# A change to a kernel

A Trainium2 kernel in Tile. Each change is traced through the code before it is run; then its result is given, and at the end why.

## The inputs

From the reference program:

~~~python
kernel_name = 'mk_conv_attn_hybrid_d2_conv_nchw128_f0d9c6'
~~~

The reference program's inputs, by name, type and shape:

~~~text
x: float32 [4, 128, 64, 64]
L0_conv_Wq: float32 [64, 128]
L0_conv_sq: float32 [64]
L0_conv_bq: float32 [64]
L0_conv_Wk: float32 [64, 128]
L0_conv_sk: float32 [64]
L0_conv_bk: float32 [64]
L0_conv_Wvg: float32 [256, 128]
L0_conv_svg: float32 [256]
L0_conv_bvg: float32 [256]
L0_conv_Wp: float32 [128, 128]
L0_conv_sp: float32 [128]
L0_conv_bp: float32 [128]
L1_attn_W: float32 [128, 128]
L1_attn_b: float32 [128]
L1_ffn_W: float32 [128, 128]
L1_ffn_V: float32 [128, 128]
L1_ffn_gamma: float32 [128]
L1_ffn_beta: float32 [128]
~~~

## The kernel

This version passes the check below.

~~~python
from collections import deque
from contextlib import ExitStack
import concourse.bass as bass
import concourse.tile as tile
from concourse import mybir
from concourse.masks import make_identity
from concourse._compat import with_exitstack
F32 = mybir.dt.float32
I32 = mybir.dt.int32
AF = mybir.ActivationFunctionType
ALU = mybir.AluOpType
AX = mybir.AxisListType
PSUM = bass.MemoryType.PSUM
DRAM = bass.MemoryType.DRAM
P = 128
B, C, N = 4, 128, 4096
DQ = 64
SCALE = DQ ** -0.5
GROUP = 4
NT = N // P
EPS_GN, EPS_LN, EPS_BN = 1e-5, 1e-5, 1e-5
QB = 512
NB = N // QB
NQ = QB // P
PAIRS = NT // 2
LAG = 2
SHIFT = 48.0
L, W = 32, 16
G = N // L
GB = QB // L
DEN_LO, DEN_HI = 2.0**-60, 2.0**100
TOL = 2.0**-18
SQ, BQ, SK, BK, SG, BG, GAMMA, BETA = range(8)
@with_exitstack
def conv_attn_hybrid_kernel(
    ctx: ExitStack,
    tc: tile.TileContext,
    x: bass.AP,
    wts: bass.AP,
    cols: bass.AP,
    rows: bass.AP,
    out: bass.AP,
):
    nc = tc.nc
    const = ctx.enter_context(tc.tile_pool(name="const", bufs=1))
    dram = ctx.enter_context(tc.tile_pool(name="dram", bufs=1, space=DRAM))
    t_d = dram.tile([B, NB, P, NQ, C], F32, name="t_d")
    t2_d = dram.tile([B, C, N], F32, name="t2_d")
    wx_d = dram.tile([B, C, N], F32, name="wx_d")
    w = const.tile([P, 8 * P], F32, name="w")
    nc.sync.dma_start(w, wts)
    w_q, w_k, w_v, w_g, w_p, w_a, w_f, v_t = (w[:, bass.ts(i, P)] for i in range(8))
    par = const.tile([P, 8], F32, name="par")
    nc.sync.dma_start(par, cols)
    bpc = const.tile([P, 1], F32, name="bpc")
    nc.sync.dma_start(bpc, rows[3:4, :].rearrange("a p -> p a"))
    bc = const.tile([P, 4, P], F32, name="bc")
    for i in range(4):
        nc.sync.dma_start(bc[:, i, :], rows[i, :].partition_broadcast(P))
    def col(i):
        return par[:, i : i + 1]
    ident = const.tile([P, P], F32, name="ident")
    make_identity(nc, ident)
    gavg = const.tile([P, P], F32, name="gavg")
    nc.gpsimd.memset(gavg, 1.0 / GROUP)
    gview = gavg.rearrange("p (g c) -> p g c", c=GROUP)
    nc.gpsimd.affine_select(
        out=gview, in_=gview, compare_op=ALU.is_ge, fill=0.0, base=0,
        pattern=[[-GROUP, P // GROUP], [0, GROUP]], channel_multiplier=1,
    )
    nc.gpsimd.affine_select(
        out=gview, in_=gview, compare_op=ALU.is_ge, fill=0.0, base=GROUP - 1,
        pattern=[[GROUP, P // GROUP], [0, GROUP]], channel_multiplier=-1,
    )
    mhalf = const.tile([P, NQ], F32, name="mhalf")
    nc.gpsimd.memset(mhalf, -0.5)
    ones = const.tile([P, 1], F32, name="ones")
    nc.gpsimd.memset(ones, 1.0)
    shift = const.tile([P, 1], F32, name="shift")
    nc.gpsimd.memset(shift, -SHIFT)
    w_vs = const.tile([P, P], F32, name="w_vs")
    nc.vector.tensor_mul(w_vs, w_v, bc[:, 0, :])
    w_ps = const.tile([P, P], F32, name="w_ps")
    nc.vector.tensor_mul(w_ps, w_p, bc[:, 2, :])
    def inv_sqrt(dst, var, eps):
        n = dst.shape[1]
        nc.gpsimd.tensor_scalar(dst, var, eps, None, ALU.add)
        nc.gpsimd.tensor_tensor(dst, dst, mhalf[:, :n], ALU.pow)
    par_ok = const.tile([P, 4], F32, name="par_ok")
    fast(
        tc, x, out, t_d, t2_d,
        dict(q=w_q, k=w_k, vs=w_vs, g=w_g, ps=w_ps, a=w_a, f=w_f, vt=v_t),
        col, par, bpc, bc, ident, gavg, ones, shift, inv_sqrt, par_ok,
    )
    with ExitStack() as st:
        ps = st.enter_context(tc.tile_pool(name="ps_f", bufs=1, space=PSUM))
        bad = const.tile([1, 1], I32, name="bad")
        n_ok = ps.tile([1, 1], F32, tag="f", name="n_ok")
        nc.tensor.matmul(n_ok, lhsT=par_ok[:, 0:1], rhs=ones, start=True, stop=True)
        nc.vector.tensor_scalar(bad, n_ok, P - 0.5, None, ALU.is_lt)
    again = nc.values_load(bad[0:1, 0:1], min_val=0, max_val=1, skip_runtime_bounds_check_because="a comparison gives 0 or 1")
    with tc.If(again > 0):
        general(
            tc, x, out, t2_d, wx_d,
            (w_q, w_k, w_vs, w_g, w_ps, w_a, w_f, v_t),
            col, par, bc, ident, gavg, inv_sqrt,
        )
def fast(
    tc, x, out, t_d, t2_d, wt, col, par, bpc, bc, ident, gavg, ones, shift, inv_sqrt, par_ok
):
    nc = tc.nc
    keep_ctx = ExitStack()
    keep = keep_ctx.enter_context(tc.tile_pool(name="keep", bufs=1))
    wxs = keep.tile([P, L, B, G], F32, name="wxs")
    bn_st = keep.tile([P, B * NB, 6], F32, name="bn_st")
    den_all = keep.tile([P, 2 * B * NT], F32, name="den_all")
    with ExitStack() as st:
        big = st.enter_context(tc.tile_pool(name="big", bufs=1))
        ep = st.enter_context(tc.tile_pool(name="ep", bufs=5))
        accp = st.enter_context(tc.tile_pool(name="accp", bufs=1))
        work = st.enter_context(tc.tile_pool(name="work", bufs=1))
        stat = st.enter_context(tc.tile_pool(name="stat", bufs=4))
        ps_s = st.enter_context(tc.tile_pool(name="ps_s", bufs=3, space=PSUM))
        ps_o = st.enter_context(tc.tile_pool(name="ps_o", bufs=1, space=PSUM))
        ps_m = st.enter_context(tc.tile_pool(name="ps_m", bufs=1, space=PSUM))
        pending: deque = deque()
        def flush():
            while pending:
                pending.popleft()()
        def attention(score_mm, bias, scale, v, key_tile, finish):
            fifo: deque = deque()
            o = None
            def weigh():
                nonlocal o
                n, p, e, acc = fifo.popleft()
                if p == 0:
                    o = ps_o.tile([P, QB], F32, tag="o", name="o")
                for h in range(2):
                    nc.tensor.matmul(
                        o, lhsT=v[:, key_tile(p, h), :], rhs=e[:, h, :],
                        start=(p == 0 and h == 0), stop=(p == PAIRS - 1 and h == 1),
                    )
                if p == PAIRS - 1:
                    finish(n, o, acc)
            for n in range(NB):
                acc = first = None
                for p in range(PAIRS):
                    ps = ps_s.tile([P, 2, QB], F32, tag="s", name="ps")
                    for h in range(2):
                        lhsT, rhs = score_mm(n, p, h)
                        nc.tensor.matmul(ps[:, h, :], lhsT=lhsT, rhs=rhs, start=True, stop=True)
                    e = ep.tile([P, 2, QB], F32, tag="e", name="e")
                    if bias is None:
                        nc.scalar.activation(e, ps, AF.Exp, scale=scale)
                    else:
                        nc.scalar.activation(e, ps, AF.Exp, bias=bias, scale=scale)
                    if p == 0:
                        first = e
                    elif p == 1:
                        acc = accp.tile([P, 2, QB], F32, tag="acc", name="acc", bufs=2)
                        nc.vector.tensor_tensor(acc, first, e, ALU.add)
                    else:
                        nc.vector.tensor_tensor(acc, acc, e, ALU.add)
                    fifo.append((n, p, e, acc))
                    if len(fifo) > LAG:
                        weigh()
                    if p % 2 == 0 and pending:
                        pending.popleft()()
            while fifo:
                weigh()
        def denominators(acc, at, rinv):
            m = ps_m.tile([P, NQ], F32, tag="m", name="md")
            for j in range(NQ):
                for h in range(2):
                    nc.tensor.matmul(
                        m[:, j : j + 1], lhsT=acc[:, h, bass.ts(j, P)], rhs=ones,
                        start=(h == 0), stop=(h == 1),
                    )
            den = den_all[:, at : at + NQ]
            nc.vector.tensor_copy(den, m)
            nc.vector.reciprocal(rinv, den)
        def layernorm(src, dst):
            mv = stat.tile([P, NQ, 2], F32, tag="mv", name="mv")
            rstd = stat.tile([P, NQ], F32, tag="rstd", name="rstd")
            for j in range(NQ):
                s6 = stat.tile([P, 6], F32, tag="s6", name="s6")
                nc.vector.bn_stats(s6, src[:, j, :])
                nc.vector.bn_aggr(mv[:, j, :], s6)
            inv_sqrt(rstd, mv[:, :, 1], EPS_LN)
            for j in range(NQ):
                nc.vector.tensor_scalar(
                    dst[:, j, :], src[:, j, :], mv[:, j, 0:1], rstd[:, j : j + 1],
                    ALU.subtract, ALU.mult,
                )
        def group_norm(b):
            xg = big.tile([P, N], F32, tag="xg", name="xg")
            for i in range(4):
                nc.sync.dma_start(xg[:, bass.ts(i, N // 4)], x[b, :, bass.ts(i, N // 4)])
            mv = stat.tile([P, 2], F32, tag="gmv", name="gmv")
            dev = stat.tile([P, 3], F32, tag="gdev", name="gdev")
            s6 = stat.tile([P, 8, 6], F32, tag="gs6", name="gs6", bufs=1)
            for i in range(8):
                nc.vector.bn_stats(s6[:, i, :], xg[:, bass.ts(i, 512)])
            nc.vector.bn_aggr(mv, s6.rearrange("p a b -> p (a b)"))
            m = ps_m.tile([P, 1], F32, tag="m", name="gm")
            nc.tensor.matmul(m, lhsT=gavg, rhs=mv[:, 0:1], start=True, stop=True)
            nc.vector.tensor_copy(dev[:, 0:1], m)
            nc.vector.tensor_sub(dev[:, 1:2], mv[:, 0:1], dev[:, 0:1])
            nc.vector.scalar_tensor_tensor(
                dev[:, 1:2], dev[:, 1:2], dev[:, 1:2], mv[:, 1:2], ALU.mult, ALU.add
            )
            m = ps_m.tile([P, 1], F32, tag="m", name="gv")
            nc.tensor.matmul(m, lhsT=gavg, rhs=dev[:, 1:2], start=True, stop=True)
            nc.vector.tensor_copy(dev[:, 2:3], m)
            inv_sqrt(dev[:, 2:3], dev[:, 2:3], EPS_GN)
            for i in range(4):
                xs = xg[:, bass.ts(i, N // 4)]
                nc.vector.tensor_scalar(
                    xs, xs, dev[:, 0:1], dev[:, 2:3], ALU.subtract, ALU.mult
                )
            return xg
        def project(xg):
            q = big.tile([P, N], F32, tag="q", name="q")
            k = big.tile([P, N // 2], F32, tag="k", name="k")
            v = big.tile([P, NT, P], F32, tag="v", name="v")
            for ch in range(N // 512):
                cs = bass.ts(ch, 512)
                ps = ps_s.tile([P, 2, 512], F32, tag="s", name="pqk")
                nc.tensor.matmul(ps[:, 0, :], lhsT=wt["q"], rhs=xg[:, cs], start=True, stop=True)
                nc.tensor.matmul(ps[:, 1, :], lhsT=wt["k"], rhs=xg[:, cs], start=True, stop=True)
                nc.vector.tensor_scalar(
                    q[:, cs], ps[:, 0, :], col(SQ), col(BQ), ALU.mult, ALU.add
                )
                h = slice(0, DQ) if ch < 4 else slice(DQ, P)
                nc.vector.tensor_scalar(
                    k[h, bass.ts(ch % 4, 512)], ps[h, 1, :], par[h, SK : SK + 1],
                    par[h, BK : BK + 1], ALU.mult, ALU.add,
                )
                pv = ps_s.tile([P, 2, 512], F32, tag="s", name="pvg")
                for i in range(4):
                    nc.tensor.matmul(
                        pv[:, 0, bass.ts(i, P)], lhsT=xg[:, bass.ts(4 * ch + i, P)], rhs=wt["vs"],
                        start=True, stop=True,
                    )
                nc.tensor.matmul(pv[:, 1, :], lhsT=wt["g"], rhs=xg[:, cs], start=True, stop=True)
                vc = v[:, bass.ts(ch, 4), :]
                nc.vector.tensor_tensor(
                    vc, pv[:, 0, :].rearrange("p (i c) -> p i c", c=P),
                    bc[:, 1:2, :].to_broadcast([P, 4, P]), ALU.add,
                )
                nc.scalar.activation(vc, vc, AF.Sigmoid)
                nc.scalar.activation(
                    xg[:, cs], pv[:, 1, :], AF.Sigmoid, bias=col(BG), scale=col(SG)
                )
                if pending:
                    pending.popleft()()
            return q, k, v
        def layer0(b, gate, q, k, v):
            h = big.tile([P, NT, C], F32, tag="h", name="h")
            qt = big.tile([P, N], F32, tag="qt", name="qt")
            def score_mm(n, p, half):
                r = bass.ts(half, DQ)
                return k[r, bass.ts(p, P)], q[r, bass.ts(n, QB)]
            def key_tile(p, half):
                return p + half * PAIRS
            def finish(n, o, acc):
                cs, ts = bass.ts(n, QB), bass.ts(n, NQ)
                og = work.tile([P, QB], F32, tag="og", name="og")
                nc.vector.tensor_tensor(og, o, gate[:, cs], ALU.mult)
                rinv = stat.tile([P, NQ], F32, tag="rinv", name="rinv")
                xb = work.tile([P, QB], F32, tag="xb", name="xb", bufs=2)
                t = work.tile([P, NQ, C], F32, tag="t", name="t", bufs=2)
                ht = work.tile([P, QB], F32, tag="th", name="ht")
                nc.sync.dma_start(xb, x[b, :, cs])
                nc.gpsimd.tensor_scalar(xb, xb, bpc, None, ALU.add)
                def sums():
                    denominators(acc, b * NT + n * NQ, rinv)
                def residual():
                    m = ps_m.tile([P, NQ, P], F32, tag="m", name="mx")
                    for j in range(NQ):
                        nc.tensor.transpose(m[:, j, :], xb[:, bass.ts(j, P)], ident)
                    nc.scalar.copy(t, m)
                def tokens():
                    m = ps_m.tile([P, NQ, P], F32, tag="m", name="mt")
                    for j in range(NQ):
                        nc.tensor.matmul(
                            m[:, j, :], lhsT=og[:, bass.ts(j, P)], rhs=wt["ps"],
                            start=True, stop=True,
                        )
                    for j in range(NQ):
                        nc.vector.scalar_tensor_tensor(
                            t[:, j, :], m[:, j, :], rinv[:, j : j + 1], t[:, j, :],
                            ALU.mult, ALU.add,
                        )
                    nc.sync.dma_start(t_d[b, n], t)
                    layernorm(t, h[:, ts, :])
                def turn():
                    m = ps_m.tile([P, QB], F32, tag="m", name="mh")
                    for j in range(NQ):
                        nc.tensor.transpose(m[:, bass.ts(j, P)], h[:, n * NQ + j, :], ident)
                    nc.scalar.copy(ht, m)
                def queries():
                    m = ps_m.tile([P, QB], F32, tag="m", name="mq")
                    nc.tensor.matmul(m, lhsT=wt["a"], rhs=ht, start=True, stop=True)
                    nc.scalar.copy(qt[:, cs], m)
                pending.extend([sums, residual, tokens, turn, queries])
            attention(score_mm, None, SCALE, v, key_tile, finish)
            return h, qt
        def layer1(b, h, qt):
            def score_mm(n, p, half):
                return qt[:, bass.ts(2 * p + half, P)], qt[:, bass.ts(n, QB)]
            def key_tile(p, half):
                return 2 * p + half
            def finish(n, o, acc):
                cs = bass.ts(n, QB)
                og = work.tile([P, QB], F32, tag="og", name="oa")
                nc.vector.tensor_copy(og, o)
                rinv = stat.tile([P, NQ], F32, tag="rinv", name="rinv")
                t = work.tile([P, NQ, C], F32, tag="t", name="t1", bufs=2)
                h2 = work.tile([P, NQ, C], F32, tag="h2", name="h2")
                th = work.tile([P, QB], F32, tag="th", name="th")
                nc.sync.dma_start(t, t_d[b, n])
                def sums():
                    denominators(acc, (B + b) * NT + n * NQ, rinv)
                def tokens():
                    m = ps_m.tile([P, NQ, P], F32, tag="m", name="mt")
                    for j in range(NQ):
                        nc.tensor.transpose(m[:, j, :], og[:, bass.ts(j, P)], ident)
                    for j in range(NQ):
                        nc.vector.scalar_tensor_tensor(
                            t[:, j, :], m[:, j, :], rinv[:, j : j + 1], t[:, j, :],
                            ALU.mult, ALU.add,
                        )
                    layernorm(t, h2)
                def result():
                    m = ps_m.tile([P, QB], F32, tag="m", name="mr")
                    for j in range(NQ):
                        nc.tensor.transpose(m[:, bass.ts(j, P)], t[:, j, :], ident)
                    t2 = work.tile([P, QB], F32, tag="xb", name="t2", bufs=2)
                    nc.scalar.copy(t2, m)
                    nc.sync.dma_start(t2_d[b, :, cs], t2)
                def turn():
                    m = ps_m.tile([P, QB], F32, tag="m", name="mh")
                    for j in range(NQ):
                        nc.tensor.transpose(m[:, bass.ts(j, P)], h2[:, j, :], ident)
                    nc.scalar.copy(th, m)
                def inputs():
                    m = ps_m.tile([P, QB], F32, tag="m", name="mw")
                    nc.tensor.matmul(m, lhsT=wt["f"], rhs=th, start=True, stop=True)
                    nc.vector.bn_stats(bn_st[:, b * NB + n, :], m)
                    nc.vector.tensor_copy(
                        wxs[:, :, b, bass.ts(n, GB)], m.rearrange("p (g i) -> p i g", i=L)
                    )
                pending.extend([sums, tokens, result, turn, inputs])
            attention(score_mm, shift, 1.0, h, key_tile, finish)
        for b in range(B):
            xg = group_norm(b)
            q, k, v = project(xg)
            flush()
            h, qt = layer0(b, xg, q, k, v)
            flush()
            layer1(b, h, qt)
        flush()
        ok = stat.tile([P, 2, 2 * B * NT], F32, tag="ok", name="ok", bufs=1)
        nc.vector.tensor_scalar(ok[:, 0, :], den_all, DEN_LO, None, ALU.is_ge)
        nc.vector.tensor_scalar(ok[:, 1, :], den_all, DEN_HI, None, ALU.is_le)
        nc.vector.tensor_reduce(par_ok[:, 1:2], ok.rearrange("p a b -> p (a b)"), AX.X, ALU.min)
    with ExitStack() as st:
        scan = st.enter_context(tc.tile_pool(name="scan", bufs=1))
        ps_r = st.enter_context(tc.tile_pool(name="ps_r", bufs=3, space=PSUM))
        t2 = scan.tile([P, B, N], F32, name="t2s")
        for b in range(B):
            nc.sync.dma_start(t2[:, b, :], t2_d[b])
        y = scan.tile([P, L, B, G], F32, name="y")
        state = scan.tile([P, B, G + 1], F32, name="state")
        nc.gpsimd.memset(state[:, :, 0:1], 0.0)
        mv = scan.tile([P, 2], F32, name="bn_mv")
        nc.vector.bn_aggr(mv, bn_st.rearrange("p a b -> p (a b)"))
        gain = scan.tile([P, 1], F32, name="gain")
        inv_sqrt(gain, mv[:, 1:2], EPS_BN)
        nc.vector.tensor_mul(gain, gain, col(GAMMA))
        bias = scan.tile([P, 1], F32, name="bias")
        nc.vector.tensor_mul(bias, mv[:, 0:1], gain)
        nc.vector.tensor_sub(bias, col(BETA), bias)
        dgain = scan.tile([P, P], F32, name="dgain")
        nc.vector.tensor_scalar(dgain, ident, gain, None, ALU.mult)
        HB = B // 2
        prev = [None, None]
        def step(i, outs, befores, first):
            for s in range(2):
                bs = slice(s * HB, (s + 1) * HB)
                ps = ps_r.tile([P, HB, G], F32, tag=f"r{s}", name="ps_r")
                nc.tensor.matmul(
                    ps, lhsT=dgain, rhs=wxs[:, i, bs, :], start=True, stop=first,
                    skip_group_check=True,
                )
                if not first:
                    nc.tensor.matmul(
                        ps, lhsT=wt["vt"], rhs=befores(bs), start=False, stop=True,
                        skip_group_check=True,
                    )
                nc.scalar.activation(outs(bs), ps, AF.Sigmoid, bias=bias)
        for i in range(L - W, L):
            if i == L - 1:
                outs = lambda bs: state[:, bs, 1:]
            else:
                outs = lambda bs, i=i: y[:, i, bs, :]
            step(i, outs, lambda bs, i=i: y[:, i - 1, bs, :], i == L - W)
        for i in range(L):
            if i == 0:
                befores = lambda bs: state[:, bs, :G]
            else:
                befores = lambda bs, i=i: y[:, i - 1, bs, :]
            step(i, lambda bs, i=i: y[:, i, bs, :], befores, False)
            if i % 4 == 3:
                for b in range(B):
                    to = t2[:, b, :].rearrange("p (g i) -> p i g", i=L)[:, i - 3 : i + 1, :]
                    nc.vector.tensor_tensor(to, to, y[:, i - 3 : i + 1, b, :], ALU.add)
                    if i == L - 1:
                        nc.sync.dma_start(out[b], t2[:, b, :])
        gap = y[:, 0, :, : G - 1]
        nc.vector.tensor_sub(gap, state[:, :, 1:G], y[:, L - 1, :, : G - 1])
        nc.vector.tensor_mul(gap, gap, gap)
        nc.vector.tensor_scalar(gap, gap, TOL * TOL, None, ALU.is_le)
        nc.vector.tensor_reduce(par_ok[:, 2:3], gap, AX.XY, ALU.min)
        nc.vector.tensor_mul(par_ok[:, 0:1], par_ok[:, 1:2], par_ok[:, 2:3])
    keep_ctx.close()
def general(tc, x, out, t2_d, wx_d, weights, col, par, bc, ident, gavg, inv_sqrt):
    nc = tc.nc
    w_q, w_k, w_vs, w_g, w_ps, w_a, w_f, v_t = weights
    QB = 256
    NQ = QB // P
    NB = N // QB
    KC = 1024
    NC = N // KC
    CS = 256
    LS = 128
    ctx = ExitStack()
    keep = ctx.enter_context(tc.tile_pool(name="gkeep", bufs=1))
    bn_st = keep.tile([P, B * NB, 6], F32, name="gbn_st")
    with ExitStack() as st:
        big = st.enter_context(tc.tile_pool(name="g_big", bufs=1))
        pp = st.enter_context(tc.tile_pool(name="g_pp", bufs=14))
        ptp = st.enter_context(tc.tile_pool(name="g_ptp", bufs=3))
        work = st.enter_context(tc.tile_pool(name="g_work", bufs=2))
        stat = st.enter_context(tc.tile_pool(name="g_stat", bufs=8))
        ps_s = st.enter_context(tc.tile_pool(name="g_ps_s", bufs=2, space=PSUM))
        ps_t = st.enter_context(tc.tile_pool(name="g_ps_t", bufs=2, space=PSUM))
        ps_o = st.enter_context(tc.tile_pool(name="g_ps_o", bufs=1, space=PSUM))
        ps_m = st.enter_context(tc.tile_pool(name="g_ps_m", bufs=1, space=PSUM))
        pending: deque = deque()
        def pop():
            if pending:
                pending.popleft()()
        def flush():
            while pending:
                pop()
        def attention(score_mm, scale, v, key_tile, finish):
            def scores(n, s):
                mx = stat.tile([P, NC], F32, tag="mx", name="mx")
                ls = stat.tile([P, NC], F32, tag="ls", name="ls")
                chunks = []
                for c in range(NC):
                    ps = ps_s.tile([P, 2, 512], F32, tag="s", name="ps")
                    for half in range(2):
                        lhsT, rhs = score_mm(n * NQ + s, c, half)
                        nc.tensor.matmul(ps[:, half, :], lhsT=lhsT, rhs=rhs, start=True, stop=True)
                    p = pp.tile([P, KC], F32, tag="p", name="p")
                    nc.vector.tensor_scalar(
                        p, ps.rearrange("p a b -> p (a b)"), scale, None, ALU.mult, ALU.max,
                        accum_out=mx[:, c : c + 1],
                    )
                    chunks.append(p)
                    pop()
                nmax = stat.tile([P, 1], F32, tag="nmax", name="nmax")
                nc.vector.tensor_reduce(nmax, mx, AX.X, ALU.max, negate=True)
                for c in range(NC):
                    nc.scalar.activation(
                        chunks[c], chunks[c], AF.Exp, bias=nmax, accum_out=ls[:, c : c + 1]
                    )
                rinv = stat.tile([P, 1], F32, tag="rinv", name="rinv")
                nc.vector.tensor_reduce(rinv, ls, AX.X, ALU.add)
                nc.vector.reciprocal(rinv, rinv)
                return chunks, rinv
            def weigh(o, probs, s, alone):
                pairs = [(c, j) for c in (2 * s, 2 * s + 1) for j in range(0, KC // P, 2)]
                ready: deque = deque()
                def products():
                    c, j, pt = ready.popleft()
                    for i in range(2):
                        nc.tensor.matmul(
                            o, lhsT=v[:, key_tile(c, j + i), :], rhs=pt[:, i, :],
                            start=(c == 0 and j + i == 0),
                            stop=(c == NC - 1 and j + i == KC // P - 1),
                        )
                for m, (c, j) in enumerate(pairs):
                    tp = ps_t.tile([P, 2, QB], F32, tag="t", name="tp")
                    for i in range(2):
                        for q in range(NQ):
                            nc.tensor.transpose(
                                tp[:, i, bass.ts(q, P)], probs[q][c][:, bass.ts(j + i, P)], ident
                            )
                    pt = ptp.tile([P, 2, QB], F32, tag="pt", name="pt")
                    if m % 2:
                        nc.scalar.copy(pt, tp)
                    else:
                        nc.vector.tensor_copy(pt, tp)
                    ready.append((c, j, pt))
                    if len(ready) > 1:
                        products()
                    if alone and m % 3 == 2:
                        pop()
                while ready:
                    products()
            before = None
            for n in range(NB + 1):
                now = []
                for s in range(NQ):
                    if n < NB:
                        now.append(scores(n, s))
                    if before is not None:
                        if s == 0:
                            o = ps_o.tile([P, QB], F32, tag="o", name="o")
                        weigh(o, [b[0] for b in before], s, n == NB)
                if before is not None:
                    finish(n - 1, o, [b[1] for b in before])
                before = now
        def layernorm(src, dst):
            mv = stat.tile([P, NQ, 2], F32, tag="mv", name="mv")
            rstd = stat.tile([P, NQ], F32, tag="rstd", name="rstd")
            for j in range(NQ):
                s6 = stat.tile([P, 6], F32, tag="s6", name="s6")
                nc.vector.bn_stats(s6, src[:, j, :])
                nc.vector.bn_aggr(mv[:, j, :], s6)
            inv_sqrt(rstd, mv[:, :, 1], EPS_LN)
            for j in range(NQ):
                nc.vector.tensor_scalar(
                    dst[:, j, :], src[:, j, :], mv[:, j, 0:1], rstd[:, j : j + 1],
                    ALU.subtract, ALU.mult,
                )
        def group_norm(b):
            xb = big.tile([P, N], F32, tag="x", name="xb")
            for i in range(2):
                nc.sync.dma_start(xb[:, bass.ts(i, N // 2)], x[b, :, bass.ts(i, N // 2)])
            xg = big.tile([P, N], F32, tag="xg", name="xg")
            mv = stat.tile([P, 2], F32, tag="gmv", name="gmv")
            dev = stat.tile([P, 3], F32, tag="gdev", name="gdev")
            def stats():
                s6 = stat.tile([P, 8, 6], F32, tag="gs6", name="gs6", bufs=1)
                for i in range(8):
                    nc.vector.bn_stats(s6[:, i, :], xb[:, bass.ts(i, 512)])
                nc.vector.bn_aggr(mv, s6.rearrange("p a b -> p (a b)"))
            def mean():
                m = ps_m.tile([P, 1], F32, tag="m", name="gm")
                nc.tensor.matmul(m, lhsT=gavg, rhs=mv[:, 0:1], start=True, stop=True)
                nc.vector.tensor_copy(dev[:, 0:1], m)
                nc.vector.tensor_sub(dev[:, 1:2], mv[:, 0:1], dev[:, 0:1])
                nc.vector.scalar_tensor_tensor(
                    dev[:, 1:2], dev[:, 1:2], dev[:, 1:2], mv[:, 1:2], ALU.mult, ALU.add
                )
            def normalise():
                m = ps_m.tile([P, 1], F32, tag="m", name="gv")
                nc.tensor.matmul(m, lhsT=gavg, rhs=dev[:, 1:2], start=True, stop=True)
                nc.vector.tensor_copy(dev[:, 2:3], m)
                inv_sqrt(dev[:, 2:3], dev[:, 2:3], EPS_GN)
                nc.vector.tensor_scalar(
                    xg, xb, dev[:, 0:1], dev[:, 2:3], ALU.subtract, ALU.mult
                )
            return xb, xg, [stats, mean, normalise]
        def project(xg):
            q = big.tile([P, N], F32, tag="q", name="q")
            k = big.tile([P, N // 2], F32, tag="k", name="k")
            v = big.tile([P, NT, P], F32, tag="v", name="v")
            for ch in range(N // 512):
                cs = bass.ts(ch, 512)
                ps = ps_s.tile([P, 2, 512], F32, tag="s", name="pqk")
                nc.tensor.matmul(ps[:, 0, :], lhsT=w_q, rhs=xg[:, cs], start=True, stop=True)
                nc.tensor.matmul(ps[:, 1, :], lhsT=w_k, rhs=xg[:, cs], start=True, stop=True)
                nc.vector.tensor_scalar(
                    q[:, cs], ps[:, 0, :], col(SQ), col(BQ), ALU.mult, ALU.add
                )
                h = slice(0, DQ) if ch < 4 else slice(DQ, P)
                nc.vector.tensor_scalar(
                    k[h, bass.ts(ch % 4, 512)], ps[h, 1, :], par[h, SK : SK + 1],
                    par[h, BK : BK + 1], ALU.mult, ALU.add,
                )
                pv = ps_s.tile([P, 2, 512], F32, tag="s", name="pvg")
                for i in range(4):
                    nc.tensor.matmul(
                        pv[:, 0, bass.ts(i, P)], lhsT=xg[:, bass.ts(4 * ch + i, P)], rhs=w_vs,
                        start=True, stop=True,
                    )
                nc.tensor.matmul(pv[:, 1, :], lhsT=w_g, rhs=xg[:, cs], start=True, stop=True)
                vc = v[:, bass.ts(ch, 4), :]
                nc.vector.tensor_tensor(
                    vc, pv[:, 0, :].rearrange("p (i c) -> p i c", c=P),
                    bc[:, 1:2, :].to_broadcast([P, 4, P]), ALU.add,
                )
                nc.scalar.activation(vc, vc, AF.Sigmoid)
                nc.scalar.activation(
                    xg[:, cs], pv[:, 1, :], AF.Sigmoid, bias=col(BG), scale=col(SG)
                )
                pop()
            return q, k, v
        def layer0(xb, gate, q, k, v):
            t = big.tile([P, NT, C], F32, tag="t", name="t")
            h = big.tile([P, NT, C], F32, tag="h", name="h")
            qt = big.tile([P, N], F32, tag="qt", name="qt")
            def score_mm(i, c, half):
                r = bass.ts(half, DQ)
                return q[r, bass.ts(i, P)], k[r, bass.ts(c, 512)]
            def key_tile(c, j):
                return (c + 4 * (j // 4)) * 4 + j % 4
            def finish(n, o, rinv):
                cs, ts = bass.ts(n, QB), bass.ts(n, NQ)
                og = work.tile([P, QB], F32, tag="og", name="og")
                nc.vector.tensor_tensor(og, o, gate[:, cs], ALU.mult)
                def tokens():
                    m = ps_m.tile([P, 2 * NQ, P], F32, tag="m", name="mt")
                    for j in range(NQ):
                        nc.tensor.transpose(m[:, j, :], xb[:, bass.ts(n * NQ + j, P)], ident)
                    for j in range(NQ):
                        nc.tensor.matmul(
                            m[:, NQ + j, :], lhsT=og[:, bass.ts(j, P)], rhs=w_ps,
                            start=True, stop=True,
                        )
                    nc.vector.tensor_tensor(
                        t[:, ts, :], m[:, :NQ, :], bc[:, 3:4, :].to_broadcast([P, NQ, P]), ALU.add
                    )
                    for j in range(NQ):
                        tj = t[:, n * NQ + j, :]
                        nc.vector.scalar_tensor_tensor(
                            tj, m[:, NQ + j, :], rinv[j], tj, ALU.mult, ALU.add
                        )
                    layernorm(t[:, ts, :], h[:, ts, :])
                ht = work.tile([P, QB], F32, tag="ht", name="ht")
                def turn():
                    m = ps_m.tile([P, QB], F32, tag="m", name="mh")
                    for j in range(NQ):
                        nc.tensor.transpose(m[:, bass.ts(j, P)], h[:, n * NQ + j, :], ident)
                    nc.scalar.copy(ht, m)
                def queries():
                    m = ps_m.tile([P, QB], F32, tag="m", name="mq")
                    nc.tensor.matmul(m, lhsT=w_a, rhs=ht, start=True, stop=True)
                    nc.vector.tensor_copy(qt[:, cs], m)
                pending.extend([tokens, turn, queries])
            attention(score_mm, SCALE, v, key_tile, finish)
            return t, h, qt
        def layer1(b, t, h, qt):
            def score_mm(i, c, half):
                return qt[:, bass.ts(i, P)], qt[:, bass.ts(2 * c + half, 512)]
            def key_tile(c, j):
                return c * (KC // P) + j
            def finish(n, o, rinv):
                cs, ts = bass.ts(n, QB), bass.ts(n, NQ)
                og = work.tile([P, QB], F32, tag="og", name="oa")
                nc.vector.tensor_copy(og, o)
                h2 = work.tile([P, NQ, C], F32, tag="h2", name="h2")
                th = work.tile([P, 2, QB], F32, tag="th", name="th")
                def tokens():
                    m = ps_m.tile([P, NQ, P], F32, tag="m", name="mt")
                    for j in range(NQ):
                        nc.tensor.transpose(m[:, j, :], og[:, bass.ts(j, P)], ident)
                    for j in range(NQ):
                        tj = t[:, n * NQ + j, :]
                        nc.vector.scalar_tensor_tensor(
                            tj, m[:, j, :], rinv[j], tj, ALU.mult, ALU.add
                        )
                    layernorm(t[:, ts, :], h2)
                def turn():
                    m = ps_m.tile([P, 2, QB], F32, tag="m", name="mh")
                    for j in range(NQ):
                        nc.tensor.transpose(m[:, 0, bass.ts(j, P)], t[:, n * NQ + j, :], ident)
                        nc.tensor.transpose(m[:, 1, bass.ts(j, P)], h2[:, j, :], ident)
                    nc.scalar.copy(th, m)
                    nc.sync.dma_start(t2_d[b, :, cs], th[:, 0, :])
                def inputs():
                    m = ps_m.tile([P, QB], F32, tag="m", name="mw")
                    nc.tensor.matmul(m, lhsT=w_f, rhs=th[:, 1, :], start=True, stop=True)
                    wx = work.tile([P, QB], F32, tag="wx", name="wx")
                    nc.vector.tensor_copy(wx, m)
                    nc.vector.bn_stats(bn_st[:, b * NB + n, :], wx)
                    nc.sync.dma_start(wx_d[b, :, cs], wx)
                pending.extend([tokens, turn, inputs])
            attention(score_mm, 1.0, h, key_tile, finish)
        xb, xg, steps = group_norm(0)
        pending.extend(steps)
        flush()
        for b in range(B):
            q, k, v = project(xg)
            flush()
            t, h, qt = layer0(xb, xg, q, k, v)
            if b + 1 < B:
                xb, xg, steps = group_norm(b + 1)
                pending.extend(steps)
            layer1(b, t, h, qt)
        flush()
    scan = ctx.enter_context(tc.tile_pool(name="g_scan", bufs=2))
    ps_r = ctx.enter_context(tc.tile_pool(name="g_ps_r", bufs=2, space=PSUM))
    mv = keep.tile([P, 2], F32, name="gbn_mv")
    nc.vector.bn_aggr(mv, bn_st.rearrange("p a b -> p (a b)"))
    gain = keep.tile([P, 1], F32, name="ggain")
    inv_sqrt(gain, mv[:, 1:2], EPS_BN)
    nc.vector.tensor_mul(gain, gain, col(GAMMA))
    last = None
    for ck in range(N // CS):
        cs = bass.ts(ck, CS)
        wx = scan.tile([P, B, CS], F32, tag="wx", name="wxc")
        nc.sync.dma_start(wx, wx_d[:, :, cs].rearrange("b h n -> h b n"))
        t2 = scan.tile([P, B, CS], F32, tag="t2", name="t2c")
        nc.sync.dma_start(t2, t2_d[:, :, cs].rearrange("b h n -> h b n"))
        wn = scan.tile([P, CS, B], F32, tag="wn", name="wn")
        nc.vector.tensor_scalar(
            wn.rearrange("p n b -> p b n"), wx, mv[:, 0:1], gain, ALU.subtract, ALU.mult
        )
        nc.vector.tensor_scalar(wn, wn, col(BETA), None, ALU.add)
        y = scan.tile([P, CS, B], F32, tag="y", name="y")
        for part in range(CS // LS):
            ps = ps_r.tile([P, LS, B], F32, tag="r", name="ps_r")
            nc.tensor.matmul(
                ps, lhsT=ident, rhs=wn[:, bass.ts(part, LS), :], start=True, stop=False,
                skip_group_check=True,
            )
            for i in range(LS):
                if last is not None:
                    nc.tensor.matmul(
                        ps[:, i, :], lhsT=v_t, rhs=last, start=False, stop=(i == LS - 1),
                        skip_group_check=True,
                    )
                last = y[:, part * LS + i, :]
                nc.scalar.activation(last, ps[:, i, :], AF.Sigmoid)
        nc.vector.tensor_tensor(t2, t2, y.rearrange("p n b -> p b n"), ALU.add)
        nc.sync.dma_start(out[:, :, cs].rearrange("b h n -> h b n"), t2)
    ctx.close()
def kernel(**inputs):
    import numpy as _np
    import concourse.bacc as _bacc
    import concourse.tile as _tile
    from concourse import mybir as _mybir
    from concourse.bass_utils import run_bass_kernel_spmd as _run
    g = {k: _np.asarray(v) for k, v in inputs.items()}
    c0 = {k[len("L0_conv_"):]: v for k, v in g.items() if k.startswith("L0_conv_")}
    mid = c0["Wvg"].shape[0] // 2
    wts = _np.concatenate(
        [
            c0["Wq"].T, c0["Wq"].T, c0["Wk"].T, c0["Wk"].T,
            c0["Wvg"].T, c0["Wp"].T, g["L1_attn_W"], g["L1_ffn_W"].T, g["L1_ffn_V"].T,
        ],
        axis=1,
    )
    cols = _np.stack(
        [
            _np.concatenate([c0["sq"], c0["sq"]]), _np.concatenate([c0["bq"], c0["bq"]]),
            _np.concatenate([c0["sk"], c0["sk"]]), _np.concatenate([c0["bk"], c0["bk"]]),
            c0["svg"][mid:], c0["bvg"][mid:], g["L1_ffn_gamma"], g["L1_ffn_beta"],
        ],
        axis=1,
    )
    rows = _np.stack([c0["svg"][:mid], c0["bvg"][:mid], c0["sp"], c0["bp"]])
    shape = g["x"].shape
    given = {"x": g["x"].reshape(B, C, N), "wts": wts, "cols": cols, "rows": rows}
    nc = _bacc.Bacc("TRN2", target_bir_lowering=False, num_devices=1)
    arrays, args = {}, []
    for name, a in given.items():
        a = _np.ascontiguousarray(a)
        arrays[f"in_{name}_dram"] = a
        args.append(nc.dram_tensor(f"in_{name}_dram", a.shape, _mybir.dt.from_np(a.dtype), kind="ExternalInput").ap())
    args.append(nc.dram_tensor("out_0_dram", (B, C, N), F32, kind="ExternalOutput").ap())
    with _tile.TileContext(nc) as tc:
        conv_attn_hybrid_kernel(tc, *args)
    r = _run(nc, [arrays], core_ids=[0])
    return r.results[0]["out_0_dram"].reshape(shape)
~~~

## The check

Each version is built for the chip and then run in the instruction-level simulator with its race detector on. The run must end, and the outputs must be finite and agree with the reference within bounds. A version can fail by a data race, a semaphore race, a deadlock, NaN or inf, wrong values, a read of memory that it has not written, or a refusal by the build. The simulator fills memory that was never written with NaN and refuses most reads of bytes that still belong to an earlier tile. Tile gives a tile its slot at its first write; tiles of one tag take their slots in the order in which the code first writes them, while other ready work may be reordered; a deadlock over slots is found when the kernel is built. The race detector takes semaphore waits and drains, with what follows from them, as order. Queue order serves between TensorE's matmuls and transposes, except in the row-tile case below; on another engine it does not order a compute instruction's write after an earlier compute instruction's read, whatever the distance. It also counts as data races, when nothing orders them, two engines on one PSUM bank and 32-partition quadrant, reads included; two matmuls from different row tiles of one tiling mode into one bank and quadrant; and two Pool instructions in which different Q7 cores both read or both write the same 16 partitions, the cores being counted from each operand's start partition. A wait on an engine's compute instruction covers its earlier compute instructions. Most reads of SBUF or PSUM bytes last written under another tensor's name are refused, padding included.

## Change 1, to the kernel above

~~~diff
--- before.py
+++ after.py
@@ -120,8 +120,8 @@
         accp = st.enter_context(tc.tile_pool(name="accp", bufs=1))
         work = st.enter_context(tc.tile_pool(name="work", bufs=1))
         stat = st.enter_context(tc.tile_pool(name="stat", bufs=4))
-        ps_s = st.enter_context(tc.tile_pool(name="ps_s", bufs=3, space=PSUM))
-        ps_o = st.enter_context(tc.tile_pool(name="ps_o", bufs=1, space=PSUM))
+        ps_s = st.enter_context(tc.tile_pool(name="ps_s", bufs=2, space=PSUM))
+        ps_o = st.enter_context(tc.tile_pool(name="ps_o", bufs=3, space=PSUM))
         ps_m = st.enter_context(tc.tile_pool(name="ps_m", bufs=1, space=PSUM))
         pending: deque = deque()
         def flush():
@@ -307,25 +307,66 @@
             attention(score_mm, None, SCALE, v, key_tile, finish)
             return h, qt
         def layer1(b, h, qt):
-            def score_mm(n, p, half):
-                return qt[:, bass.ts(2 * p + half, P)], qt[:, bass.ts(n, QB)]
-            def key_tile(p, half):
-                return 2 * p + half
-            def finish(n, o, acc):
+            oacc = big.tile([P, NB, QB], F32, tag="q", name="oacc")
+            dd = [big.tile([P, 2, NQ, NQ, NQ, 32], F32, tag="v", name="dd")]
+            tt = [big.tile([P, 2, NQ, NQ, NQ, 32], F32, tag="xg", name="tt"),
+                  big.tile([P, 1, NQ, NQ, NQ, 32], F32, tag="k", name="tt1")]
+            slots = accp.tile([P, NT, NB], F32, tag="acc", name="slots", bufs=2)
+            fifo: deque = deque()
+            turned: deque = deque()
+            clock = 0
+            n_turned = 0
+            def direct():
+                n, a, i, e, o = fifo.popleft()
+                for half in range(2):
+                    nc.tensor.matmul(
+                        o, lhsT=h[:, NQ * a + 2 * i + half, :], rhs=e[:, half, :],
+                        start=(a == n and i == 0 and half == 0),
+                        stop=(a == 0 and i == 1 and half == 1),
+                    )
+                if a == 0 and i == 1:
+                    close(n, o)
+            def reversed_products():
+                _, n, a, t = turned.popleft()
+                ot = ps_o.tile([P, QB], F32, tag="o", name="ot")
+                for j in range(NQ):
+                    nc.tensor.matmul(
+                        ot, lhsT=h[:, NQ * n + j, :],
+                        rhs=t[:, :, j, :, :].rearrange("q p k j -> q k p j"),
+                        start=(j == 0), stop=(j == NQ - 1),
+                    )
+                nc.vector.tensor_reduce(
+                    slots[:, bass.ts(n, NQ), a], t.rearrange("q p b k j -> q b p (k j)"),
+                    AX.XY, ALU.add,
+                )
+                if n == NB - 1:
+                    nc.vector.tensor_copy(oacc[:, a, :], ot)
+                else:
+                    nc.vector.tensor_tensor(oacc[:, a, :], oacc[:, a, :], ot, ALU.add)
+                if a == 0:
+                    finish(n)
+            def close(n, o):
+                if n == NB - 1:
+                    nc.vector.tensor_copy(oacc[:, n, :], o)
+                else:
+                    nc.vector.tensor_tensor(oacc[:, n, :], oacc[:, n, :], o, ALU.add)
+                if n == 0:
+                    finish(n)
+            def finish(n):
                 cs = bass.ts(n, QB)
-                og = work.tile([P, QB], F32, tag="og", name="oa")
-                nc.vector.tensor_copy(og, o)
                 rinv = stat.tile([P, NQ], F32, tag="rinv", name="rinv")
                 t = work.tile([P, NQ, C], F32, tag="t", name="t1", bufs=2)
                 h2 = work.tile([P, NQ, C], F32, tag="h2", name="h2")
                 th = work.tile([P, QB], F32, tag="th", name="th")
                 nc.sync.dma_start(t, t_d[b, n])
-                def sums():
-                    denominators(acc, (B + b) * NT + n * NQ, rinv)
                 def tokens():
+                    at = (B + b) * NT + n * NQ
+                    den = den_all[:, at : at + NQ]
+                    nc.vector.tensor_reduce(den, slots[:, bass.ts(n, NQ), :], AX.X, ALU.add)
+                    nc.vector.reciprocal(rinv, den)
                     m = ps_m.tile([P, NQ, P], F32, tag="m", name="mt")
                     for j in range(NQ):
-                        nc.tensor.transpose(m[:, j, :], og[:, bass.ts(j, P)], ident)
+                        nc.tensor.transpose(m[:, j, :], oacc[:, n, bass.ts(j, P)], ident)
                     for j in range(NQ):
                         nc.vector.scalar_tensor_tensor(
                             t[:, j, :], m[:, j, :], rinv[:, j : j + 1], t[:, j, :],
@@ -351,8 +392,58 @@
                     nc.vector.tensor_copy(
                         wxs[:, :, b, bass.ts(n, GB)], m.rearrange("p (g i) -> p i g", i=L)
                     )
-                pending.extend([sums, tokens, result, turn, inputs])
-            attention(score_mm, shift, 1.0, h, key_tile, finish)
+                pending.extend([tokens, result, turn, inputs])
+            for n in range(NB - 1, -1, -1):
+                o = None
+                for a in range(n, -1, -1):
+                    if a < n:
+                        d = dd[0][:, n_turned % 2]
+                        k3 = n_turned % 3
+                        t = tt[0][:, k3] if k3 < 2 else tt[1][:, 0]
+                        n_turned += 1
+                    for i in range(2):
+                        ps = ps_s.tile([P, 2, QB], F32, tag="s", name="ps")
+                        e = ep.tile([P, 2, QB], F32, tag="e", name="e")
+                        for half in range(2):
+                            at = NQ * a + 2 * i + half
+                            nc.tensor.matmul(
+                                ps[:, half, :], lhsT=qt[:, bass.ts(at, P)],
+                                rhs=qt[:, bass.ts(n, QB)], start=True, stop=True,
+                            )
+                        for half in range(2):
+                            at = NQ * a + 2 * i + half
+                            nc.scalar.activation(
+                                e[:, half, :], ps[:, half, :], AF.Exp, bias=shift,
+                                accum_out=slots[:, at, n : n + 1],
+                            )
+                            if a < n:
+                                nc.vector.transpose(
+                                    d.rearrange("q f b k j -> q k b f j")[:, 2 * i + half],
+                                    e[:, half, :].rearrange("q (b f j) -> q b f j", b=NQ, f=NQ),
+                                )
+                        if o is None:
+                            o = ps_o.tile([P, QB], F32, tag="o", name="o")
+                        fifo.append((n, a, i, e, o))
+                        clock += 1
+                        if len(fifo) > LAG:
+                            direct()
+                            if a == n and i == 0:
+                                direct()
+                        if turned and turned[0][0] <= clock:
+                            reversed_products()
+                        elif pending:
+                            pending.popleft()()
+                    if a < n:
+                        for p in range(NQ):
+                            for f in range(NQ):
+                                nc.sync.dma_start(
+                                    t[bass.ts(f, 32), p], d[bass.ts(p, 32), f]
+                                )
+                        turned.append((clock + 4, n, a, t))
+            while fifo:
+                direct()
+            while turned:
+                reversed_products()
         for b in range(B):
             xg = group_norm(b)
             q, k, v = project(xg)
~~~

### Trace

1. Hunks in diff order.
 - Pools: `ps_s` bufs 3 to 2 (tiles of two banks), `ps_o` bufs 1 to 3, `ps_m` stays 1.
 - `layer1` head: `oacc` under tag `q`, `dd` under `v`, `tt` under `xg` and `k`, `slots` under `acc`. New `direct`, `reversed_products`, `close`, `finish(n)`.
 - `finish`/`tokens`: `og` and `sums` go; the denominator comes from `slots`, the transposes read `oacc`.
 - `pending.extend` loses `sums`, and `attention` is replaced by a loop with n from 7 down and a from n down: scores, Exp with `accum_out`, VectorE transposes, 16 DMAs per off-diagonal block.

2. Space. PSUM: 2*2 + 3*1 + 1 = 8 banks, exactly the 8 available. SBUF: `oacc` has 8*512 = 4096 floats, as `q` has. `dd` has 2*4*4*4*32 = 4096, as `v` has. `tt[0]` has 4096 as `xg`, `tt1` 2048 as `k`. `slots` has 256 floats against 1024 for `acc`. No slot grows.

3. Is half of the score matrix enough? The scores were `qt[keys]` against `qt[queries]`, symmetric, with one bias -48 everywhere. E for (n,a) transposed is E for (a,n), so the mathematics holds; the denominators keep their range.

4. Transpose layout. `e[:, half]` has partition = key in tile, free = b*128 + f*32 + j. The 32x32 block transpose (the Trainium skill's VectorE page allows 32x32 blocks only) puts key row 32p+jk, query jq at partition 32p+jq, column jk. The output view at k = 2i+half gives d[32p+jq, f, b, k, jk]. i in {0,1} and half in {0,1} fill k = 0..3. Both operands have shape [128,4,4,32], fp32, in SBUF.

5. DMAs: `t[bass.ts(f, 32), p]` from `d[bass.ts(p, 32), f]` gives t[32f+jq, p, b, k, jk] = E(key 128k+32p+jk, query 128b+32f+jq). Partition is stepped by dim 0 only, so the addressing rule for SBUF DMA is kept. The 16 DMAs cover 4 partition groups times 4 values of p, hence all of t.

6. Reverse product: lhsT is `h[:, NQ*n+j, :]`, rhs `t[:, :, j]` viewed as q,k,p,j, so columns run 128k+32p+jk, the natural key order. Free size 4*4*32 = 512 against an `ot` of 512, one bank. The moving view has three free dims. Columns land in block a of `oacc`, as meant.

7. Are all `slots` bytes written? The Exp writes `slots[:, at, n]` for at in block a <= n. The reduction writes tiles of block n at column a < n: `(k j)` merges with unit stride, and XY sums p and 128 keys, leaving 4 values. Together they fill 8 columns for every tile. `den` then reduces 8 columns to [128,4], per token on its partition. Covered.

8. Buffer rotation. A block turned at step s has due time clock+4, two steps on. It is popped at i=1 of step s+2, before the DMAs of that step, so at most three blocks of t are live and slot s mod 3 is read before turn s+3 in program order. Diagonal steps add only slack. `dd` alternates two halves; its DMAs precede the reusing transposes in the trace. Tile tracks both as write-after-read with semaphores, for `dd` on DMA completion.

9. FIFO of direct products. Row 7: entries 1 and 2 wait, entry 3 pops entry 1. At the start of row 6 the length is 3, `direct()` runs twice and the second pop is (7,0,i=1), which closes row 7. Then the length is 1, and at i=1 it is 2, no pop. Row 0: i=0 closes row 1, i=1 pops nothing, the drain pops two. Start is set at (a==n, i=0, half=0), stop at (a=0, i=1, half=1), in a bank of its own per `o`. `ot` uses another bank. Three `e` tiles waiting fit in 5 slots.

10. First writes of `oacc`. Block 7 is copied by `close(7)`. Blocks 0..6 are copied by reversed (7,a). Could `close(6)` add before (7,6) is copied? Row 6 ends 14 clocks after row 7 and (7,6) was due long before. (6,a) follows (7,a) in `turned`. No read of unwritten bytes.

11. When does `finish` run? For n>0, after reversed (n,0); `close(n)` came one clock into the next row, three clocks earlier. Contributions to n come from larger n', ahead in `turned`. Row 0: (1,0) is due four clocks after row 1, but row 0 has two, so the drain calls `close(0)` and `finish(0)` before reversed (1,0). Does `tokens(0)` read `oacc` too early? The drains pop nothing from `pending`, so `tokens(0)` is traced only after (1,0) has been added. It closes.

12. Slot tag `t`, bufs 2, at the end. Counting from row 2: `finish(3)` at clock 4, its four closures at 5, 6, 7, 9; `finish(2)` at 10, `tokens(2)` at 11, `result(2)` at 12. The drain then loads t for 0 and 1. The t of row 2 has had its last reader traced. Two live tiles, two slots.

13. Tag `q` across batches. `pending` is not flushed before `project(b+1)`. There the new `q` is written at ch=0, while `tokens(0)` is popped at ch=2 and `tokens(1)` at ch=6, both reading `oacc` in the only `q` slot. Is this a cycle? The new write waits for those transposes. They need `ps_m` slots, whose earlier users are group_norm's `gm`, `gv`, the row-2 tail and, for `tokens(1)`, row 0's closures; none reads the new `q`. Their inputs `oacc`, `slots`, t were written earlier. `ps_s` stalls with two tiles held, but no pending closure uses `ps_s`. `h2`, `th`, `xb` tags also carry no dependence on `project`. Since ready work may be reordered past the blocked write, the wait resolves; the order within the tag is kept.

14. The other reused tags: `tt`, `tt1`, `dd` have their last readers inside `layer1`, before `group_norm(b+1)` and `project` write them. At entry, after `flush()`, layer 0's readers of gate, q, k, v and acc have been emitted. `slots` shares two slots with `acc`; its last reader `tokens(1)` precedes the new layer0. No cycle.

15. Engine rules: `accum_out` goes to an SBUF [128,1] column; ACT reads each half in its own bank after PE; no Pool instruction touches PSUM. `oacc` adds read one PSUM input. No narrow PSUM write.

16. Forecast. No certain fault shows. The riskiest access is the new `q` write while later-traced `tokens` still read `oacc`, closed by the independence of `nc.tensor.transpose(m[:, j, :], oacc[:, n, bass.ts(j, P)], ident)` from anything in `project`. Remaining doubt lies in that slot wait and in how the builder takes the multi-dim transpose and matmul views. A pass is expected.

Verdict before the run: it passes the check (chance of passing: 75 in 100).

### Result

The version passed the check. It also gave the right result on a Trainium2 chip.

## Why change 1 passed

A near version deadlocked:

~~~text
DeadlockException: Deadlock detected!
Tile oa_3482 (needed by I-3483, InstTensorTensor from kernel.py::354) is waiting for a slot of tag 'og' of pool 'work' (bufs=1); all of that tag's slots are held by oa_3431.
Tile q_3532 (needed by I-3538, InstTensorScalarPtr from kernel.py::231) is waiting for a slot of tag 'q' (without tag= or offset=, a tile's tag is its name) of pool 'big' (bufs=1); all of that tag's slots are held by oacc_1816.
Tile pvg_3560 (needed by I-3561, InstMatmult from kernel.py::241) is waiting for a slot of tag 's' of pool 'ps_s' (bufs=2); all of that tag's slots are held by pqk_3535, pqk_3555.
[cut]
~~~

From that version to this one:

~~~diff
--- before.py
+++ after.py
@@ -346,17 +346,13 @@
                 if a == 0:
                     finish(n)
-            ogs = {}
             def close(n, o):
-                og = work.tile([P, QB], F32, tag="og", name="oa")
                 if n == NB - 1:
-                    nc.vector.tensor_copy(og, o)
+                    nc.vector.tensor_copy(oacc[:, n, :], o)
                 else:
-                    nc.vector.tensor_tensor(og, o, oacc[:, n, :], ALU.add)
-                ogs[n] = og
+                    nc.vector.tensor_tensor(oacc[:, n, :], oacc[:, n, :], o, ALU.add)
                 if n == 0:
                     finish(n)
             def finish(n):
                 cs = bass.ts(n, QB)
-                og = ogs.pop(n)
                 rinv = stat.tile([P, NQ], F32, tag="rinv", name="rinv")
                 t = work.tile([P, NQ, C], F32, tag="t", name="t1", bufs=2)
@@ -371,5 +367,5 @@
                     m = ps_m.tile([P, NQ, P], F32, tag="m", name="mt")
                     for j in range(NQ):
-                        nc.tensor.transpose(m[:, j, :], og[:, bass.ts(j, P)], ident)
+                        nc.tensor.transpose(m[:, j, :], oacc[:, n, bass.ts(j, P)], ident)
                     for j in range(NQ):
                         nc.vector.scalar_tensor_tensor(
~~~

The place most likely to break is the end of `layer1`, where block 0 closes before block 1 is finished. The drain runs `direct()`, so `close(0)` calls `finish(0)`. Only then does `reversed_products()` for (1,0) call `finish(1)`. So `tokens(0)` is queued before `tokens(1)`. Here `close` writes `nc.vector.tensor_tensor(oacc[:, n, :], oacc[:, n, :], o, ALU.add)`, and each block has its own region of a tile that already holds its slot.

The near version put that sum in tag `og` with one slot. The message has `oa_3482` waiting for `oa_3431`, likely blocks 0 and 1. Block 1's tile is freed only by `tokens(1)`. That needs the single `m` slot after `tokens(0)`, and `tokens(0)` needs block 0's `og`: a cycle. The `q` and `pvg` waits follow, since `oacc` and the `pqk` tiles stay held.

The same line keeps the values right. (1,0) is added to `oacc[:, 0, :]` after `close(0)` but before `tokens(0)` reads it. The near version's `og` would have missed that term (not run).

The rule comes from the check's text and the message: tiles of one tag are granted slots in order of first write, and a tile waits while all of its tag's slots are held.

The trace in hindsight. The forecast was right. Steps 11 and 13 decided it: `tokens(0)` is traced after (1,0) is added, and the blocked write of the new `q` waits only on work that does not need `project`. One false detail, in step 11: "three clocks earlier", said for all n>0. By step 12's clock, `close(1)` is at 11 and (1,0) is due at 14, but it runs in the drain after clock 12; three clocks holds for n from 2 to 7. The order is unaffected. The result settles step 16's doubts, the `q` slot wait and the builder's acceptance of the multi-dim views. Step 13 relied on Tile reordering ready work past the blocked write, which the check's text states.

To carry over. When a deferred closure reads a tile from a single-slot tag, compare the order in which those tiles are first written with the order in which their readers are queued, especially in the final drain, and include the other single-slot tags the readers use.
